# A change to a kernel

A Trainium2 kernel in raw Bass. Each change is traced through the code before it is run; then its result is given, and at the end why.

## The inputs

From the reference program:

~~~python
kernel_name = 'mk_vit_tower_d1_tok_img1024_r4_7b8331'
~~~

The reference program's inputs, by name, type and shape:

~~~text
x: float32 [8, 512, 256, 4]
L0_tok_weight: float32 [256, 4]
L0_tok_weighted_sum: float32 [256, 256]
L0_attn_qkv_w: float32 [768, 256]
L0_attn_qkv_b: float32 [768]
L0_attn_out_w: float32 [256, 256]
L0_attn_out_b: float32 [256]
L0_ffn_Wg: float32 [256, 8]
L0_ffn_bg: float32 [8]
L0_ffn_W1: float32 [8, 256, 1024]
L0_ffn_b1: float32 [8, 1024]
L0_ffn_W2: float32 [8, 1024, 256]
L0_ffn_b2: float32 [8, 256]
~~~

## The kernel

This version passes the check below. Parts that the changes do not touch are left out, as marked.

~~~python
from contextlib import ExitStack
import concourse.bass as bass
from concourse import mybir
F32 = mybir.dt.float32
F32R = mybir.dt.float32r
F16 = mybir.dt.float16
I32 = mybir.dt.int32
ALU = mybir.AluOpType
ACT = mybir.ActivationFunctionType
AX = mybir.AxisListType
P = 128
BATCHES = 8
TOKENS = 512
TT = TOKENS // P
D = 256
DK = D // P
TAPS = 4
XK = D * TAPS // P
HEADS = 16
HD = D // HEADS
GROUPS = HEADS // 4
QKV = 3 * D
EXPERTS = 8
HIDDEN = 1024
HM = HIDDEN // P
CHUNKS = EXPERTS * HM
LAG = 3
HBUFS = 4
UNITS = GROUPS * TT
LN_EPS = 1e-5
NORM_EPS = 1e-12
SCORE_SCALE = HD ** -0.5
ONE_BITS = 127 << 23
EXPONENT = 0x7F800000
RSQRT_GUESS = 0x5F1FFFF9
FIRST_STEP = 0.703952253
FIRST_GAP = 2.38924456
THIRD = 0.375
TOP = 2.0 ** 14
FLOOR = 2.0 ** -40
def attention_order(alone=False, first_ffn=False):
# ... lines 42 to 44 left out
    mix, unit = (FIRST_MIX, [u - 0.6 * sooner for u in UNIT]) if first_ffn else (LATER_MIX, LATER_UNIT)
# ... lines 46 to 50 left out
    steps += [(mix[TT - 1] + 0.5, "ln1", 0), (norm, "qk_norm", 0), (20.0 if later else 24.0, "out_bias", 0)]
    if alone:
        early = ["mix_weights 0", "split_half 0", "mix_weights 1", "split_half 1", "split 1", "split 2",
                 "projections 0", "mix 0", "split 3", "mix 1", "ln1_half 0", "mix 2", "mix 3", "ln1_turn 0", "ln1_turn 1",
                 "ln1_half 1", "qkv 0", "rotate 0", "ln1_turn 2", "qkv 1", "rotate 1", "ln1_turn 3", "qkv 2",
                 "rotate 2", "qkv 3", "rotate 3", "qk_norm 0", "unit 0", "unit 1", "stack 0", "unit 2", "stack 1",
                 "key_turn 0", "key_copy 0", "unit 3", "stack 2", "key_turn 1", "key_copy 1", "stack 3", "key_turn 2",
                 "key_copy 2", "key_turn 3", "key_copy 3", "projections 1"]
        steps = [(0.1 * k, name.split()[0], int(name.split()[1])) for k, name in enumerate(early)]
        steps.append((30.0, "out_bias", 0))
    first, pace, behind = (LATER_FIRST, LATER_PACE, 1.5) if later else (25.6, PACE, 0)
# ... lines 62 to 85 left out
PACE = 0.66
LATER_MIX = [None, None, 0.6, 2.1]
LATER_TURN, LATER_GAP, LATER_NORM = 4.6, 1.45, 11.0
LATER_UNIT = [12.8, 14.1, 15.4, 16.7]
LATER_FIRST, LATER_PACE = 20.2, 0.82
FIRST_MIX = [3.6, 4.3, 5.2, 6.3]
FIRST_ATT = [0.0, 1.7, 2.5, 3.4]
UNIT = [18.55, 19.4, 20.2, 21.0]
PIECES = 4
def bodies():
# ... lines 96 to 99 left out
        at = {2: (None, -7.5, -3.55, -3.5, 0.2, 0.9, 3.2, 3.9),
              3: (-3.8, -1.85, 0.2, 4.5, 4.7, 5.3, 5.9, 6.5),
              6: (0.6, 2.0, 3.2, 3.5, 4.3, 5.0, 5.7, 6.4)}.get(e, (0.6, 2.0, 3.7, 3.9, 4.4, 5.0, 5.7, 6.4))
# ... lines 103 to 120 left out
            while waiting and waiting[0][0] < c + 1:
                order.append(waiting.pop(0)[1:])
        return order
    between = {("scores", 0): [("v_max", 0), ("maxima", 0), ("maxima", 1), ("reduce", 0), ("scales", 0),
                               ("parts", 0), ("parts", 1), ("parts", 2), ("parts", 3)],
               ("scores", 12): [("maxima", 2), ("maxima", 3), ("reduce", 1), ("scales", 1), ("parts", 4), ("parts", 5)],
               ("scores", 20): [("parts", 6), ("parts", 7)], ("scores", 28): [("maxima", 4)],
               ("scores", 10): [("stack_b2", 0)],
               ("split_ahead", 0): [("f1", 0), ("f1", 1), ("f1", 2)],
               ("gates_turn", 0): [("f1", 3)]}
# ... lines 131 to 134 left out
def exps_first(order):
    order = list(order)
    for passed, step in (("parts", ("scores",)), ("f1", ("scores", "gates"))):
        for k in range(len(order) - 1):
            if order[k][0] == passed and order[k + 1][0] in step:
                order[k], order[k + 1] = order[k + 1], order[k]
    return order
class Signal:
    def __init__(self, sem, per_batch):
        self.sem, self.per_batch = sem, per_batch
    def at(self, batch, count):
        return batch * self.per_batch + count
def wait(eng, signal, batch, count):
    value = signal.at(batch, count)
    if not (isinstance(value, int) and value <= 0):
        eng.wait_ge(signal.sem, value)
class Chain:
    def __init__(self, sem):
        self.sem, self.count = sem, 0
    def link(self, eng, ins):
        ins.then_inc(self.sem, 1)
        self.count += 1
        eng.wait_ge(self.sem, self.count)
def build(nc, x_t, mix_w, mix_sum_t, qkv_w_t, qkv_b, out_w_t, out_b, gate_w, gate_b, w1, b1_t, w2, b2,
          rope_cos, rope_sin, unit, out):
    first_order, second_order, merged, last_order = bodies()
    w1_parts = nc.dram_tensor("w1_parts", [EXPERTS, P, 2, DK, HIDDEN], F16, kind="Internal").ap()
    w2_parts = nc.dram_tensor("w2_parts", [EXPERTS, P, 2, HM, D], F16, kind="Internal").ap()
    with ExitStack() as ctx:
        def sb(name, shape, dt=F32):
            return ctx.enter_context(nc.sbuf_tensor(name, shape, dt))
        def bank(name):
            return ctx.enter_context(nc.psum_tensor(name, [P, 512], F32))
        def two_banks(name):
            return ctx.enter_context(nc.psum_tensor(name, [P, 2, 512], F32))
        def sem(name):
            return ctx.enter_context(nc.semaphore(name))
        def signal(name, per_batch):
            return Signal(sem(name), per_batch)
        ident = sb("ident", [P, P])
        mix = sb("mix", [P, 2, XK, D], F32R)
        qkvw = sb("qkvw", [P, 2, DK, QKV], F32R)
        outw = sb("outw", [P, 2, DK, D], F32R)
        qkvb = sb("qkvb", [P, QKV])
# ... lines 179 to 193 left out
        resid = sb("resid", [P, TT, D])
        normed = sb("normed", [P, TT, D])
        turned_h = sb("turned_h", [P, 2, DK, P], F32R)
        turned_l = sb("turned_l", [P, 2, DK, P], F32R)
        qk = sb("qk", [P, TT, 2 * D])
        tmp_a = sb("tmp_a", [P, 2 * D])
        tmp_b = sb("tmp_b", [P, 2 * D])
        stack = sb("stack", [P, 2, HEADS, 4, HD], F16)
        qt = sb("qt", [P, HEADS // 2, TOKENS], F16)
        kt = sb("kt", [P, HEADS // 2, TOKENS], F16)
        v16 = sb("v16", [P, 2, TT, HEADS, 2, HD], F16)
        v32 = v16[:].rearrange("p a t h s d -> p (a t h s d)").bitcast(F32)\
# ... lines 206 to 223 left out
        squares = [probs[0][:, t, :] for t in range(TT)]
# ... lines 225 to 228 left out
        mean = sb("mean", [P, TT])
# ... lines 230 to 232 left out
        y1 = sb("y1", [P, TT * 2 * HEADS])
# ... lines 234 to 241 left out
        wg3 = sb("wg3", [P, TT, 3, EXPERTS], F32R)
        turned_gates = sb("turned_gates", [P, TOKENS], F32R)
# ... lines 244 to 249 left out
        hl = [sb(f"hl{i}", [P, TOKENS], F16) for i in range(HBUFS)]
# ... lines 251 to 253 left out
        pow2 = sb("pow2", [P, 2])
        inv2 = sb("inv2", [P, 2])
        scl = sb("scl", [P, 2])
        vmx = sb("vmx", [P, DK])
        vmxr = sb("vmxr", [P, DK])
        vbound = sb("vbound", [P, 2])
        vscl = sb("vscl", [P, 2])
        both_s = two_banks("bank_s")
        bank_s = [both_s[:, i, :] for i in range(2)]
        bank_m = bank("bank_m")
        bank_o = bank("bank_o")
        both_h = two_banks("bank_h")
        bank_h = [both_h[:, i, :] for i in range(2)]
        bank_f = [bank(f"bank_f{i}") for i in range(2)]
        turn_ps = bank_m[:, :].rearrange("p (k t) -> p k t", t=P)
        tile_ps = [b[:, 0:DK * P].rearrange("p (k t) -> p k t", t=P) for b in (bank_m, bank_o)]
        consts_in = sem("consts_in")
        pool_consts = sem("pool_consts")
        rope_in = sem("rope_in")
        rope_apart = sem("rope_apart")
        qk_apart = sem("qk_apart")
        b2_in = sem("b2_in")
# ... lines 276 to 279 left out
        v_max = sem("v_max")
# ... lines 281 to 286 left out
        maxima = sem("maxima")
        maxima_all = sem("maxima_all")
        maxima_summed = sem("maxima_summed")
        scales = sem("scales")
# ... lines 291 to 302 left out
        resid_out = signal("resid_out", TT)
        ln1_out = signal("ln1_out", TT)
# ... lines 305 to 309 left out
        qkv_out = signal("qkv_out", TT)
        v_out = signal("v_out", TT)
        v_biased = sem("v_biased")
        squared = signal("squared", TT)
        summed = signal("summed", TT)
        qk_unit = signal("qk_unit", TT)
        stack_hi = signal("stack_hi", 2 * TT)
        stack_ready = signal("stack_ready", 2 * TT)
        keys_turned = sem("keys_turned")
        stack_turned = [signal(f"stack_turned{a}", 16 * TT) for a in range(2)]
        scored = signal("scored", 4 * UNITS)
        exped = signal("exped", 2 * UNITS)
        halved = signal("halved", 2 * UNITS)
# ... lines 323 to 342 left out
        att_v = Chain(sem("att_v"))
# ... lines 344 to 353 left out
        def sums_bank(e):
            return (bank_o if e == EXPERTS - 1 else bank_m)[:, 0:3]
        def x_rows(b, t):
            return spare_w1[:, t - 2] if b == 0 and t >= 2 else xraw[t % 2]
        def x_parts(b, t, half):
            return odd_x[half] if b == 0 and t % 2 else (xh[:, half_x[half]], xl[:, half_x[half]])
        def x_landed(eng, b, t):
            if b == 0 and t >= 2:
                eng.wait_ge(x_first[t - 2], 16)
            else:
                wait(eng, x_in[t % 2], b, 16 * (t // 2 + 1) - (16 if b else 0))
        def x_free(eng, b, t, half):
            back = 2 if b == 0 else 1
            if t >= back or b:
                wait(eng, x_used, b, 2 * (t - back) + half + 1)
        def score_banks(n, alone):
            return both_h if alone and n % 2 else both_s
        def qkv_banks(t, alone):
            return bank_h if alone and t % 2 else bank_s
        def key_bank(t):
            return bank_f[t % 2][:, :].bitcast(F16).rearrange("p (h t) -> p h t", t=P)
        def stack_of(b, t):
            if t < 2:
                return stacks[t]
            return more_stacks[:, t - 2] if b == 0 else spare_stacks[t - 2]
        def stack_slots(b, t, a):
            stack_t = stack_of(b, t)
            high, low = ((stack_t[:, 0, :, 0:4:2, :], stack_t[:, 0, :, 1:4:2, :]) if a == 0 else
                         (stack_t[:, 1, :, 0:2, :], stack_t[:, 1, :, 2:4, :]))
            values = units_at[:, t % 2, a * D:(a + 1) * D].rearrange("p (h d) -> p h d", d=HD)
            return high, low, values.unsqueeze(2).broadcast_to([P, HEADS, 2, HD])
        def piece(p, part):
            half, quarter = divmod(p % PIECES, PIECES // 2)
            w = (w2s if half else w1s)[p // PIECES % 2]
            cut = slice(1024 * quarter, 1024 * (quarter + 1))
            return (w[:, part].rearrange("p k n -> p (k n)")[:, cut],
                    raw[:, 2048 * half:2048 * (half + 1)][:, cut], scl[:, half:half + 1])
        def run(eng, steps):
            def ordered(steps_):
                return exps_first(steps_) if eng is nc.scalar else steps_
            for stage, n in ordered(first_order):
                steps(stage, n, 0 if stage == "f1" else None, 0)
            for stage, n in ordered(second_order):
                steps(stage, n, 0, 1)
            for i in range(1, BATCHES - 1):
                for stage, n in ordered(merged):
                    steps(stage, n, i, i + 1)
            for stage, n in last_order:
                steps(stage, n, BATCHES - 1, None)
        taps = raw[:, 0:TAPS * D].rearrange("p (t o) -> p t o", t=TAPS)
        sums = raw[:, TAPS * D:(TAPS + DK) * D].rearrange("p (k o) -> p k o", k=DK)
# ... lines 405 to 414 left out
        def split_pairs(eng, out_ap, in_ap):
            return eng.tensor_copy(out_ap.rearrange("p (h s f) -> p h s f", s=2, f=HD // 2),
                                   in_ap.rearrange("p (h f s) -> p h s f", s=2, f=HD // 2))
        def make_mix(eng, half):
            rows = made.rearrange("p (k o) -> p k o", o=D)
            eng.wait_ge(mix_in[0], 32)
            if half:
                eng.wait_ge(mix_in[1], 16)
            for k in range(XK)[half_x[half]]:
                ins = eng.tensor_tensor(rows[:, k, :], sums[:, k % DK, :], taps[:, k // DK, :], ALU.mult)
            ins.then_inc(mix_made[half], 1)
        @block.sync
        def _(sp):
            def load_x(b, tiles):
                for t in tiles:
                    if b:
                        wait(sp, x_lo, b, 2 * (t - 1))
                        wait(sp, x_hi, b, 2 * (t - 1))
                    sp.dma_start(x_rows(b, t)[:], x_t[b * TT + t])\
                        .then_inc(x_first[t - 2] if b == 0 and t >= 2 else x_in[t % 2].sem, 16)
# ... lines 435 to 454 left out
            def load_raw_w1(e):
                if e:
                    sp.wait_ge(parts_lo, PIECES * (e - 1) + PIECES // 2)
                else:
                    sp.wait_ge(set_lo, 2)
                sp.dma_start(raw[:, 0:2048].rearrange("p (k n) -> p k n", k=DK),
                             w1[e].rearrange("(k p) n -> p k n", p=P)).then_inc(raw_in[0], 16)
            def load_raw_w2(e):
                if e:
                    sp.wait_ge(parts_lo, PIECES * e)
                sp.dma_start(raw[:, 2048:4096].rearrange("p (k n) -> p k n", k=HM),
                             w2[e].rearrange("(k p) n -> p k n", p=P)).then_inc(raw_in[1], 16)
            def load_raw(e):
                load_raw_w1(e)
                load_raw_w2(e)
            def store_parts(e):
                sp.wait_ge(parts_hi, PIECES * (e + 1))
                sp.wait_ge(parts_lo, PIECES * (e + 1))
                sp.dma_start(w1_parts[e], w1s[e % 2][:]).then_inc(parts_out[e % 2], 16)
                sp.dma_start(w2_parts[e], w2s[e % 2][:]).then_inc(parts_out[e % 2], 16)
            def load_expert(b, e):
                s = e % 2
                wait(sp, z_ready, b, HM * (e - 1))
                sp.dma_start(w1s[s][:], w1_parts[e]).then_inc(w1_in[s].sem, 16)
                wait(sp, f2_done, b, HM * (e - 1))
                sp.dma_start(w2s[s][:], w2_parts[e]).then_inc(w2_in[s].sem, 16)
            def turn_stacks(b, tiles):
                for t in tiles:
                    for a in range(2 if b else 1):
                        wait(sp, stack_ready, b, 2 * t + a + 1)
                        if t == 0:
                            wait(sp, scored, b, 0)
                        else:
                            wait(sp, stack_turned[a], b, 16 * t)
                        sp.dma_start_transpose((qt, kt)[a][:, :, t * P:(t + 1) * P],
                                               stack_of(b, t)[:, a].rearrange("p h s d -> p (h s d)"))\
                          .then_inc(stack_turned[a].sem, 16)
            def store(b):
                for half in range(2):
                    tiles = slice(TT // 2 * half, TT // 2 * (half + 1))
                    wait(sp, acc_done, b, EXPERTS * TT - TT // 2 * (1 - half))
                    sp.dma_start(out[b].rearrange("(t p) d -> p t d", p=P)[:, tiles], accs[b % 2][:, tiles])\
                      .then_inc(stored.sem, 16)
            load_raw_w2(0)
            load_raw_w1(0)
            load_x(1, [0, 1])
            turn_stacks(0, range(TT))
            load_raw(1)
            store_parts(0)
            load_raw(2)
# ... lines 505 to 539 left out
        def _(pool):
            def steps(stage, n, fb, ab):
                if stage == "f1" and fb == 0:
                    wait(pool, h_hi, fb, 2 * (n + 1))
                    wait(pool, f2_done, fb, n - HBUFS + 1)
                    pool.tensor_tensor(hl[n % HBUFS][:], h32[n % 2][:], hh[n % HBUFS][:], ALU.subtract)\
                        .then_inc(h_lo.sem, 1)
                elif stage == "projections" and n == 1:
                    for t in range(TT):
                        wait(pool, v_out, ab, t + 1)
                        pool.tensor_tensor(v32[:, t, :, 0, :], v32[:, t, :, 0, :],
                                           qkvb[:, 2 * D:QKV].rearrange("p (h d) -> p h d", d=HD), ALU.add)\
                            .then_inc(v_biased, 1)
                elif stage == "v_scaled":
                    wait(pool, weighed, 1, UNITS)
                    pool.wait_ge(maxima_summed, EXPERTS - 2)
                    pool.memset(v16[:, 0, :, :, 1, :], 1.0)
                    pool.memset(v16[:, 1, :, :, 1, :], 0.0).then_inc(v_filled, 1)
                elif stage == "v_max":
                    pool.wait_ge(v_max, 1)
                    pool.partition_all_reduce(vmxr[:], vmx[:], P, bass.bass_isa.ReduceOp.max).then_inc(v_max_all, 1)
                elif stage == "reduce":
                    pool.wait_ge(maxima, 3 * (n + 1))
                    if n:
                        pool.wait_ge(scales, n)
                    pool.partition_all_reduce(mxr[:], mx[:], P, bass.bass_isa.ReduceOp.max).then_inc(maxima_all, 1)
                elif stage == "out_bias":
                    wait(pool, ln1_out, ab, TT)
                    if fb is None:
                        wait(pool, scored, ab, 2)
                    pool.tensor_tensor(resid[:], resid[:], outb[:].unsqueeze(1).broadcast_to([P, TT, D]),
                                       ALU.add).then_inc(resid_biased.sem, 1)
            pool.memset(v32[:, :, :, 1, :], 1.0).then_inc(pool_consts, 1)
            pool.wait_ge(proj_in[0], 16)
            for k in range(DK):
                ins = split_pairs(pool, qk[:, k, :], apart[:, k, 0:2 * D])
            ins.then_inc(qk_apart, 1)
            pool.wait_ge(rope_in, 16 * 3)
            split_pairs(pool, qkvb[:, 0:2 * D], raw_bias)
            for dst, src in ((cos, raw_cos), (sin, raw_sin)):
                ins = split_pairs(pool, dst[:].rearrange("p t d -> p (t d)"), src)
            ins.then_inc(rope_apart, 1)
            pool.wait_ge(consts_in, 16 * 6)
            pool.tensor_copy(hl[0][:, 0:P], ident[:]).then_inc(pool_consts, 1)
            run(pool, steps)
        @block.scalar
        def _(act):
            def copy(out_ap, in_ap):
                return act.activation(out_ap, in_ap, ACT.Copy)
            def split_x(b, t, halves):
                x_landed(act, b, t)
                for half in halves:
                    x_free(act, b, t, half)
                    copy(x_parts(b, t, half)[0], x_rows(b, t)[:, half_x[half]]).then_inc(x_hi.sem, 1)
            def steps(stage, n, fb, ab):
# ... lines 595 to 604 left out
                elif stage == "projections":
                    act.wait_ge(proj_in[n], 16)
                    if n == 0:
                        copy(qkvw[:, 0, :, 2 * D:QKV], apart[:, :, 2 * D:QKV])
                        act.wait_ge(qk_apart, 1)
                        copy(qkvw[:, 0, :, 0:2 * D], qk[:, 0:DK, :]).then_inc(set_hi, 1)
                    else:
                        copy(outw[:, 0].rearrange("p k n -> p (k n)"), raw_out).then_inc(set_hi, 1)
                elif stage == "mix" and fb is None:
                    wait(act, x_used, ab, 2 * (n + 1))
                    copy(resid[:, n, :], bank_s[n % 2][:, 0:D]).then_inc(resid_out.sem, 1)
                elif stage == "qkv" and fb is None:
                    wait(act, qkv_done, ab, n + 1)
                    if n == 0:
                        act.wait_ge(pool_consts, 1)
                    copy(v32[:, n, :, 0, :],
                         qkv_banks(n, True)[1][:, 0:D].rearrange("p (h d) -> p h d", d=HD)).then_inc(v_out.sem, 1)
                elif stage == "ln1_turn":
                    wait(act, ln1_turned, ab, n + 1)
                    if n >= 2:
                        wait(act, qkv_done, ab, n - 1)
                    wait(act, projected, ab, 0)
                    copy(turned_h[:, n % 2], tile_ps[n % 2]).then_inc(ln1_hi.sem, 1)
                elif stage == "rotate":
                    wait(act, qkv_out, ab, n + 1)
                    wait(act, weighed, ab, 0)
                    act.activation(squares[n], qk[:, n, :], ACT.Square).then_inc(squared.sem, 1)
                elif stage == "stack":
                    wait(act, qk_unit, ab, n + 1)
                    for a in range(2):
                        wait(act, weighed, ab, 0)
                        high, _, unit_qk = stack_slots(ab, n, a)
                        copy(high, unit_qk).then_inc(stack_hi.sem, 1)
                elif stage == "key_copy":
                    act.wait_ge(keys_turned, n + 1)
                    copy(kt[:, :, n * P:(n + 1) * P], key_bank(n)).then_inc(stack_turned[1].sem, 16)
                elif stage == "scores":
                    u, half = divmod(n, 2)
                    if ab < 2:
                        terms = probs[u % 2][:, 2 * half:2 * half + 2, :]
# ... lines 645 to 701 left out
        def _(pe):
            def parts(out_ap, high, low, w, lo_w, start=True, stop=True):
                n = len(high)
                for k in range(n):
                    pe.matmul(out_ap, high[k], w[k], start=start and k == 0, stop=False, skip_group_check=True)
                    pe.matmul(out_ap, high[k], lo_w[k], start=False, stop=False, skip_group_check=True)
                    last = pe.matmul(out_ap, low[k], w[k], start=False, stop=stop and k == n - 1,
                                     skip_group_check=True)
                return last
            def turn(signal_, t, source):
                for k in range(DK):
                    last = pe.transpose(tile_ps[t % 2][:, k, :], source(k), ident[:])
                last.then_inc(signal_.sem, 1)
            def steps(stage, n, fb, ab):
                if stage == "mix_ahead":
                    if ab + 1 < BATCHES:
                        steps("mix", n, fb, ab + 1)
                elif stage == "mix":
                    wait(pe, mixed_out, ab, n - 1)
                    wait(pe, resid_out, ab, n - 1)
                    if ab > 1 and n < 2:
                        wait(pe, h2_out, ab, 0)
                    elif ab == 1 and n < 2 or ab > 1:
                        wait(pe, accn_ready, ab, 0)
                    for half in range(2):
# ... lines 727 to 732 left out
                        last = parts(bank_s[n % 2][:, 0:D], [high[:, k % (XK // 2), :] for k in ks], [low[:, k % (XK // 2), :] for k in ks],
                                     [mix[:, 0, k, :] for k in ks], [mix[:, 1, k, :] for k in ks],
                                     start=half == 0, stop=half == 1)
                        last.then_inc(x_used.sem, 1)
                elif stage == "ln1_turn":
                    wait(pe, ln1_out, ab, n + 1)
                    if n >= 2:
                        wait(pe, ln1_lo, ab, n - 1)
                    elif n == 1:
                        wait(pe, ln2_wide, ab, 0)
                    else:
                        wait(pe, gt_out, ab, 0)
                        if ab == 1:
                            pe.wait_ge(scales, 3)
                    if n == 0 and fb is None:
                        pe.wait_ge(consts_in, 16 * 6)
                    turn(ln1_turned, n, lambda k: normed[:, n, k * P:(k + 1) * P])
                elif stage == "qkv":
# ... lines 751 to 757 left out
                    elif fb is not None:
                        wait(pe, qkv_out, ab, n)
                        wait(pe, v_out, ab, n)
                    at_qk, at_v = qkv_banks(n, fb is None)
# ... lines 762 to 765 left out
                    high = [turned_h[:, n % 2, k, :] for k in range(DK)]
                    low = [turned_l[:, n % 2, k, :] for k in range(DK)]
                    parts(at_qk[:, :], high, low, [qkvw[:, 0, k, 0:2 * D] for k in range(DK)],
                          [qkvw[:, 1, k, 0:2 * D] for k in range(DK)])
                    last = parts(at_v[:, 0:D], high, low, [qkvw[:, 0, k, 2 * D:QKV] for k in range(DK)],
                                 [qkvw[:, 1, k, 2 * D:QKV] for k in range(DK)])
                    last.then_inc(qkv_done.sem, 1)
                elif stage == "key_turn":
                    if n == 0:
                        pe.wait_ge(pool_consts, 2)
                    else:
                        wait(pe, stack_turned[1], ab, 16 * (n - 1))
                    wait(pe, stack_ready, ab, 2 * n + 2)
                    for h in range(HEADS // 2):
                        last = pe.transpose(key_bank(n)[:, h, :],
                                            stack_of(ab, n)[:, 1, 2 * h:2 * h + 2].rearrange("p h s d -> p (h s d)"),
                                            hl[0][:, 0:P])
                    last.then_inc(keys_turned, 1)
                elif stage == "scores":
                    (g, tile), half = divmod(n // 2, TT), n % 2
                    if n == 0:
                        for turned in stack_turned:
                            wait(pe, turned, ab, 16 * TT)
                        wait(pe, qkv_out, ab, TT)
                        wait(pe, v_out, ab, TT)
                    wait(pe, exped, ab, n - (1 if fb is None else 0))
                    for j in range(2):
                        h = 4 * g + 2 * half + j
                        lo = 64 * j
                        pe.matmul(score_banks(n, fb is None)[:, j, :], kt[lo:lo + 64, h // 2, tile * P:(tile + 1) * P],
                                  qt[lo:lo + 64, h // 2, :], start=True, stop=True).then_inc(scored.sem, 1)
                elif stage == "weigh":
                    g, tile = divmod(n, TT)
# ... lines 799 to 842 left out
                elif stage == "project":
# ... lines 844 to 849 left out
                    last = parts(bank_s[n % 2][:, 0:D], [turned_h[:, n % 2, k, :] for k in range(DK)],
                                 [turned_l[:, n % 2, k, :] for k in range(DK)], [outw[:, 0, k, :] for k in range(DK)],
                                 [outw[:, 1, k, :] for k in range(DK)])
                    last.then_inc(projected.sem, 1)
                elif stage == "ln2_turn":
                    wait(pe, ln2_out, ab, n + 1)
                    wait(pe, att_lo, ab, TT)
                    if n >= 2:
# ... lines 858 to 937 left out
        def _(dve):
# ... lines 939 to 951 left out
            def norm_scale(tiles, of):
                st, g, m, v = of[:, tiles], gap[:, tiles], mean[:, tiles], var[:, tiles]
                dve.tensor_tensor(g, st[:, :, 0, 1], st[:, :, 1, 1], ALU.subtract)
                dve.tensor_tensor(m, st[:, :, 0, 1], st[:, :, 1, 1], ALU.add)
                att_v.link(dve, dve.tensor_tensor(v, st[:, :, 0, 2], st[:, :, 1, 2], ALU.add))
                dve.tensor_scalar(m, m, 0.5, None, ALU.mult)
                dve.tensor_scalar(v, v, 1.0 / D, LN_EPS, ALU.mult, ALU.add)
                att_v.link(dve, dve.scalar_tensor_tensor(g, g, 0.25, g, ALU.mult, ALU.mult))
                att_v.link(dve, dve.tensor_tensor(v, v, g, ALU.add))
                rsqrt(v, tiles)
            def split_x(b, t, halves):
                x_landed(dve, b, t)
                for half in halves:
                    high, low = x_parts(b, t, half)
                    wait(dve, x_hi, b, 2 * t + half + 1)
                    x_free(dve, b, t, half)
                    dve.tensor_tensor(low, x_rows(b, t)[:, half_x[half]], high.bitcast(F32), ALU.subtract)\
                        .then_inc(x_lo.sem, 1)
            def relu_low(fb, n):
                if fb == 1 and n == 0:
                    wait(dve, h_lo, fb, 0)
                wait(dve, h_hi, fb, 2 * (n + 1))
                wait(dve, f2_done, fb, n - HBUFS + 1)
                dve.tensor_tensor(hl[n % HBUFS][:], h32[n % 2][:], hh[n % HBUFS][:], ALU.subtract)\
                   .then_inc(h_lo.sem, 1)
            def steps(stage, n, fb, ab):
# ... lines 978 to 1009 left out
                elif stage == "mix":
# ... lines 1011 to 1014 left out
                    else:
                        dve.tensor_copy(resid[:, n, :], bank_s[n % 2][:, 0:D]).then_inc(resid_out.sem, 1)
                    dve.bn_stats(mixed_stats[:, n].rearrange("p h s -> p (h s)"), mixed)\
                       .then_inc(mixed_out.sem, 1)
                elif stage == "ln1":
# ... lines 1020 to 1022 left out
                    for t in range(TT):
                        dve.tensor_scalar(normed[:, t, :], resid[:, t, :], mean[:, t:t + 1], y1[:, t:t + 1],
                                          ALU.subtract, ALU.mult).then_inc(ln1_out.sem, 1)
                elif stage == "ln1_half":
                    wait(dve, mixed_out, ab, TT // 2 * (n + 1))
                    norm_scale(slice(TT // 2 * n, TT // 2 * (n + 1)), mixed_stats)
                    wait(dve, resid_out, ab, TT // 2 * (n + 1))
                    for t in range(TT // 2 * n, TT // 2 * (n + 1)):
                        dve.tensor_scalar(normed[:, t, :], resid[:, t, :], mean[:, t:t + 1], y1[:, t:t + 1],
                                          ALU.subtract, ALU.mult).then_inc(ln1_out.sem, 1)
                elif stage == "ln1_turn":
                    if n == 0 and fb is None:
                        dve.wait_ge(consts_in, 16 * 6)
                    wait(dve, ln1_hi, ab, n + 1)
                    if n >= 2:
# ... lines 1038 to 1041 left out
                elif stage == "qkv":
# ... lines 1043 to 1046 left out
                    if n == 0 and ab == 0:
                        dve.wait_ge(rope_apart, 1)
                        dve.wait_ge(set_lo, 3)
                    dve.tensor_tensor(qk[:, n, :], at_qk[:, :], qkvb[:, 0:2 * D], ALU.add).then_inc(qkv_out.sem, 1)
                    if ab >= 2:
                        values = tmp_b[:, 0:D]
                        wait(dve, summed, ab, n)
# ... lines 1054 to 1060 left out
                                          qkvb[:, 2 * D:QKV].rearrange("p (h d) -> p h d", d=HD), ALU.add)\
                           .then_inc(v_out.sem, 1)
                elif stage == "rotate":
                    row = qk[:, n, :]
                    wait(dve, qkv_out, ab, n + 1)
                    if ab >= 2:
                        wait(dve, v_out, ab, n + 1)
                    dve.tensor_tensor(tmp_a[:].rearrange("p (h d) -> p h d", d=HD),
                                      row.rearrange("p (h d) -> p h d", d=HD),
                                      cos[:, n, :].unsqueeze(1).broadcast_to([P, 2 * HEADS, HD]), ALU.mult)
                    pairs = row.rearrange("p (h s f) -> p h s f", s=2, f=HD // 2)
                    swapped = tmp_b[:].rearrange("p (h s f) -> p h s f", s=2, f=HD // 2)
                    sines = sin[:, n, :].rearrange("p (s f) -> p s f", s=2)
                    for side in range(2):
                        s = sines[:, side].unsqueeze(1).broadcast_to([P, 2 * HEADS, HD // 2])
                        ins = dve.tensor_tensor(swapped[:, :, side], pairs[:, :, 1 - side], s, ALU.mult)
                    att_v.link(dve, ins)
                    wait(dve, squared, ab, n + 1)
                    dve.tensor_tensor(row, tmp_a[:], tmp_b[:], ALU.add)
                    dve.tensor_reduce(ss[:, n, :], squares[n].rearrange("p (h d) -> p h d", d=HD), AX.X, ALU.add)\
                       .then_inc(summed.sem, 1)
                elif stage == "qk_norm":
# ... lines 1083 to 1086 left out
                elif stage == "unit":
                    wait(dve, weighed, ab, 0)
                    if n >= 2:
                        wait(dve, stack_ready, ab, 2 * (n - 1))
                    scale = y1[:, n * 2 * HEADS:(n + 1) * 2 * HEADS].unsqueeze(2)\
                        .broadcast_to([P, 2 * HEADS, HD])
# ... lines 1093 to 1095 left out
                elif stage == "stack":
                    wait(dve, qk_unit, ab, n + 1)
                    for a in range(2):
                        high, low, unit_qk = stack_slots(ab, n, a)
                        wait(dve, stack_hi, ab, 2 * n + a + 1)
                        dve.tensor_tensor(low, unit_qk, high, ALU.subtract).then_inc(stack_ready.sem, 1)
                elif stage == "halves":
                    u, half = divmod(n, 2)
                    high, low = (halves[u % 2][:, part, 2 * half:2 * half + 2, :] for part in range(2))
                    wait(dve, weighed, ab, u - 1)
                    wait(dve, exped, ab, n + 1)
                    half_v.link(dve, dve.tensor_copy(high, exps[n % 3]))
                    dve.tensor_tensor(low, exps[n % 3], high, ALU.subtract).then_inc(halved.sem, 1)
                elif stage == "out_turn":
                    wait(dve, o_turned, ab, n + 1)
                    rows = bank_m[:, :].rearrange("p (t j d) -> p t j d", t=TT, j=4)
                    att_v.link(dve, dve.reciprocal(rc[:], rows[:, :, :, HD]))
# ... lines 1113 to 1234 left out
            def stack_b2():
                dve.wait_ge(b2_in, 16 * 3)
                dve.wait_ge(consts_in, 16 * 6)
                b2_made.link(dve, dve.tensor_copy(b2sb[:], b2raw[:]))
                dve.tensor_reduce(b2low[:], ident[0:3 * EXPERTS, 2 * EXPERTS:3 * EXPERTS], AX.X, ALU.add)
                b2_made.link(dve, dve.scalar_tensor_tensor(b2raw[:], b2sb[:].bitcast(F32), -2.0, b2raw[:],
                                                           ALU.mult, ALU.add))
                b2_made.link(dve, dve.scalar_tensor_tensor(b2sb[:], b2raw[:], b2low[:], b2sb[:].bitcast(F32),
                                                           ALU.mult, ALU.add))
# ... lines 1244 to 1264 left out
_OUTS = [((8, 512, 256), "float32")]
def _rope_tables(np):
    pos = np.arange(TOKENS, dtype=np.float32)
    half = HD // 2
    inv = (np.float32(1.0) / np.power(np.float32(2500), np.arange(half, dtype=np.float32) / np.float32(half)))
    theta = (pos[:, None] * inv.astype(np.float32)[None, :]).astype(np.float32)
    s, c = np.sin(theta), np.cos(theta)
    cos = np.repeat(c, 2, axis=1)
    sin = np.stack([-s, s], axis=-1).reshape(TOKENS, HD)
    return [np.ascontiguousarray(a.reshape(TT, P, HD).transpose(1, 0, 2)).astype(np.float32) for a in (cos, sin)]
def kernel(**inputs):
# ... lines 1276 to 1302 left out
    for name, a in laid.items():
        a = _np.ascontiguousarray(a)
        arrays[f"in_{name}_dram"] = a
        args.append(nc.dram_tensor(f"in_{name}_dram", a.shape, _mybir.dt.from_np(a.dtype), kind="ExternalInput").ap())
    for n, (shape, dtype) in enumerate(_OUTS):
        dt = _mybir.dt.from_np(_np.dtype(dtype))
        args.append(nc.dram_tensor(f"out_{n}_dram", shape, dt, kind="ExternalOutput").ap())
# ... lines 1310 to 1314 left out
~~~

## The check

Each version is built for the chip and then run in the instruction-level simulator with its race detector on. The run must end, and the outputs must be finite and agree with the reference within bounds. A version can fail by a data race, a semaphore race, a deadlock, NaN or inf, wrong values, a read of memory that it has not written, or a refusal by the build. The simulator fills memory that was never written with NaN and refuses most reads of bytes that still belong to an earlier tile. The race detector takes semaphore waits and drains, with what follows from them, as order. Queue order serves between TensorE's matmuls and transposes, except in the row-tile case below; on another engine it does not order a compute instruction's write after an earlier compute instruction's read, whatever the distance. It also counts as data races, when nothing orders them, two engines on one PSUM bank and 32-partition quadrant, reads included; two matmuls from different row tiles of one tiling mode into one bank and quadrant; and two Pool instructions in which different Q7 cores both read or both write the same 16 partitions, the cores being counted from each operand's start partition. A wait on an engine's compute instruction covers its earlier compute instructions. Most reads of SBUF or PSUM bytes last written under another tensor's name are refused, padding included.

## Change 1, to the kernel above

~~~diff
--- before.py
+++ after.py
@@ -51,11 +51,11 @@
     steps += [(mix[TT - 1] + 0.5, "ln1", 0), (norm, "qk_norm", 0), (20.0 if later else 24.0, "out_bias", 0)]
     if alone:
         early = ["mix_weights 0", "split_half 0", "mix_weights 1", "split_half 1", "split 1", "split 2",
-                 "projections 0", "mix 0", "split 3", "mix 1", "ln1_half 0", "mix 2", "mix 3", "ln1_turn 0", "ln1_turn 1",
-                 "ln1_half 1", "qkv 0", "rotate 0", "ln1_turn 2", "qkv 1", "rotate 1", "ln1_turn 3", "qkv 2",
+                 "projections 0", "mix 0", "split 3", "mix 1", "ln1_half 0", "mix 2", "ln1_apply 0", "mix 3",
+                 "ln1_turn 0", "ln1_turn 1", "ln1_half 1", "ln1_apply 1", "qkv 0", "rotate 0", "ln1_turn 2", "qkv 1", "rotate 1", "ln1_turn 3", "qkv 2",
                  "rotate 2", "qkv 3", "rotate 3", "qk_norm 0", "unit 0", "unit 1", "stack 0", "unit 2", "stack 1",
-                 "key_turn 0", "key_copy 0", "unit 3", "stack 2", "key_turn 1", "key_copy 1", "stack 3", "key_turn 2",
-                 "key_copy 2", "key_turn 3", "key_copy 3", "projections 1"]
+                 "key_turn 0", "key_copy 0", "unit 3", "stack 2", "query_turn 2", "stack 3", "query_copy 2",
+                 "query_turn 3", "query_copy 3", "projections 1", "key_turn 1", "key_copy 1"]
         steps = [(0.1 * k, name.split()[0], int(name.split()[1])) for k, name in enumerate(early)]
         steps.append((30.0, "out_bias", 0))
     first, pace, behind = (LATER_FIRST, LATER_PACE, 1.5) if later else (25.6, PACE, 0)
@@ -121,10 +121,12 @@
             while waiting and waiting[0][0] < c + 1:
                 order.append(waiting.pop(0)[1:])
         return order
-    between = {("scores", 0): [("v_max", 0), ("maxima", 0), ("maxima", 1), ("reduce", 0), ("scales", 0),
+    between = {("scores", 1): [("key_turn", 2), ("key_copy", 2)],
+               ("scores", 3): [("key_turn", 3), ("key_copy", 3)],
+               ("scores", 0): [("v_max", 0), ("maxima", 0), ("maxima", 1), ("reduce", 0), ("scales", 0),
                                ("parts", 0), ("parts", 1), ("parts", 2), ("parts", 3)],
-               ("scores", 12): [("maxima", 2), ("maxima", 3), ("reduce", 1), ("scales", 1), ("parts", 4), ("parts", 5)],
-               ("scores", 20): [("parts", 6), ("parts", 7)], ("scores", 28): [("maxima", 4)],
+               ("scores", 15): [("maxima", 2), ("maxima", 3), ("reduce", 1), ("scales", 1), ("parts", 4), ("parts", 5)],
+               ("scores", 23): [("parts", 6), ("parts", 7)], ("scores", 31): [("maxima", 4)],
                ("scores", 10): [("stack_b2", 0)],
                ("split_ahead", 0): [("f1", 0), ("f1", 1), ("f1", 2)],
                ("gates_turn", 0): [("f1", 3)]}
@@ -254,6 +256,7 @@
         pow2 = sb("pow2", [P, 2])
         inv2 = sb("inv2", [P, 2])
         scl = sb("scl", [P, 2])
+        shift = sb("shift", [P, TT])
         vmx = sb("vmx", [P, DK])
         vmxr = sb("vmxr", [P, DK])
         vbound = sb("vbound", [P, 2])
@@ -269,6 +272,7 @@
         tile_ps = [b[:, 0:DK * P].rearrange("p (k t) -> p k t", t=P) for b in (bank_m, bank_o)]
         consts_in = sem("consts_in")
         pool_consts = sem("pool_consts")
+        idle_tile = sem("idle_tile")
         rope_in = sem("rope_in")
         rope_apart = sem("rope_apart")
         qk_apart = sem("qk_apart")
@@ -316,6 +320,11 @@
         stack_hi = signal("stack_hi", 2 * TT)
         stack_ready = signal("stack_ready", 2 * TT)
         keys_turned = sem("keys_turned")
+        queries_turned = sem("queries_turned")
+        shifted = sem("shifted")
+        bias_hi = sem("bias_hi")
+        bias_lo = sem("bias_lo")
+        rotated = sem("rotated")
         stack_turned = [signal(f"stack_turned{a}", 16 * TT) for a in range(2)]
         scored = signal("scored", 4 * UNITS)
         exped = signal("exped", 2 * UNITS)
@@ -372,6 +381,8 @@
             return bank_h if alone and t % 2 else bank_s
         def key_bank(t):
             return bank_f[t % 2][:, :].bitcast(F16).rearrange("p (h t) -> p h t", t=P)
+        def query_bank(t):
+            return (bank_m, bank_o)[t % 2][:, :].bitcast(F16).rearrange("p (h t) -> p h t", t=P)
         def stack_of(b, t):
             if t < 2:
                 return stacks[t]
@@ -498,7 +509,7 @@
             load_raw_w2(0)
             load_raw_w1(0)
             load_x(1, [0, 1])
-            turn_stacks(0, range(TT))
+            turn_stacks(0, range(TT // 2))
             load_raw(1)
             store_parts(0)
             load_raw(2)
@@ -569,6 +580,7 @@
                         wait(pool, scored, ab, 2)
                     pool.tensor_tensor(resid[:], resid[:], outb[:].unsqueeze(1).broadcast_to([P, TT, D]),
                                        ALU.add).then_inc(resid_biased.sem, 1)
+            pool.memset(hl[1][:], 0.0).then_inc(idle_tile, 1)
             pool.memset(v32[:, :, :, 1, :], 1.0).then_inc(pool_consts, 1)
             pool.wait_ge(proj_in[0], 16)
             for k in range(DK):
@@ -613,19 +625,28 @@
                 elif stage == "mix" and fb is None:
                     wait(act, x_used, ab, 2 * (n + 1))
                     copy(resid[:, n, :], bank_s[n % 2][:, 0:D]).then_inc(resid_out.sem, 1)
+                    if n == 1:
+                        act.wait_ge(consts_in, 16 * 6)
+                        act.activation(wg3[:, 0, 0, 0:1], ident[:, 0:1], ACT.Identity, bias=ident[:, 32:33])
+                        act.wait_ge(rope_apart, 1)
+                        copy(turned_gates[:], qkvb[:, 0:2 * D]).then_inc(bias_hi, 1)
                 elif stage == "qkv" and fb is None:
                     wait(act, qkv_done, ab, n + 1)
-                    if n == 0:
-                        act.wait_ge(pool_consts, 1)
+                    act.activation(squares[n], qkv_banks(n, True)[0][:, :], ACT.Square).then_inc(squared.sem, 1)
                     copy(v32[:, n, :, 0, :],
                          qkv_banks(n, True)[1][:, 0:D].rearrange("p (h d) -> p h d", d=HD)).then_inc(v_out.sem, 1)
+                elif stage == "ln1_apply":
+                    act.wait_ge(shifted, n + 1)
+                    for t in range(TT // 2 * n, TT // 2 * (n + 1)):
+                        act.activation(normed[:, t, :], resid[:, t, :], ACT.Identity, bias=shift[:, t:t + 1],
+                                       scale=y1[:, t:t + 1]).then_inc(ln1_out.sem, 1)
                 elif stage == "ln1_turn":
                     wait(act, ln1_turned, ab, n + 1)
                     if n >= 2:
                         wait(act, qkv_done, ab, n - 1)
                     wait(act, projected, ab, 0)
                     copy(turned_h[:, n % 2], tile_ps[n % 2]).then_inc(ln1_hi.sem, 1)
-                elif stage == "rotate":
+                elif stage == "rotate" and fb is not None:
                     wait(act, qkv_out, ab, n + 1)
                     wait(act, weighed, ab, 0)
                     act.activation(squares[n], qk[:, n, :], ACT.Square).then_inc(squared.sem, 1)
@@ -638,6 +659,10 @@
                 elif stage == "key_copy":
                     act.wait_ge(keys_turned, n + 1)
                     copy(kt[:, :, n * P:(n + 1) * P], key_bank(n)).then_inc(stack_turned[1].sem, 16)
+                elif stage == "query_copy" and n == 2:
+                    wait(act, stack_turned[0], ab, 16)
+                    act.wait_ge(queries_turned, 1)
+                    copy(qt[:, :, n * P:(n + 1) * P], query_bank(n)).then_inc(stack_turned[0].sem, 16)
                 elif stage == "scores":
                     u, half = divmod(n, 2)
                     if ab < 2:
@@ -708,6 +733,9 @@
                     last = pe.matmul(out_ap, low[k], w[k], start=False, stop=stop and k == n - 1,
                                      skip_group_check=True)
                 return last
+            def idle_products(count, bank_=bank_f[0]):
+                for _ in range(count):
+                    pe.matmul(bank_[:, :], hl[1][:, 0:P], hl[1][:, :], start=True, stop=True, skip_group_check=True)
             def turn(signal_, t, source):
                 for k in range(DK):
                     last = pe.transpose(tile_ps[t % 2][:, k, :], source(k), ident[:])
@@ -717,6 +745,9 @@
                     if ab + 1 < BATCHES:
                         steps("mix", n, fb, ab + 1)
                 elif stage == "mix":
+                    if n == 0 and fb is None:
+                        pe.wait_ge(idle_tile, 1)
+                        idle_products(20)
                     wait(pe, mixed_out, ab, n - 1)
                     wait(pe, resid_out, ab, n - 1)
                     if ab > 1 and n < 2:
@@ -734,6 +765,8 @@
                                      [mix[:, 0, k, :] for k in ks], [mix[:, 1, k, :] for k in ks],
                                      start=half == 0, stop=half == 1)
                         last.then_inc(x_used.sem, 1)
+                    if n == TT - 1 and fb is None:
+                        idle_products(4)
                 elif stage == "ln1_turn":
                     wait(pe, ln1_out, ab, n + 1)
                     if n >= 2:
@@ -766,10 +799,16 @@
                     high = [turned_h[:, n % 2, k, :] for k in range(DK)]
                     low = [turned_l[:, n % 2, k, :] for k in range(DK)]
                     parts(at_qk[:, :], high, low, [qkvw[:, 0, k, 0:2 * D] for k in range(DK)],
-                          [qkvw[:, 1, k, 0:2 * D] for k in range(DK)])
+                          [qkvw[:, 1, k, 0:2 * D] for k in range(DK)], stop=fb is not None)
+                    if fb is None:
+                        pe.wait_ge(bias_lo, 1)
+                        pe.matmul(at_qk[:, :], wg3[:, 0, 0, 0:1].broadcast_to([P, P]), turned_gates[:, :], start=False,
+                                  stop=True, skip_group_check=True)
                     last = parts(at_v[:, 0:D], high, low, [qkvw[:, 0, k, 2 * D:QKV] for k in range(DK)],
                                  [qkvw[:, 1, k, 2 * D:QKV] for k in range(DK)])
                     last.then_inc(qkv_done.sem, 1)
+                    if fb is None:
+                        idle_products(1 if n < TT - 1 else 16)
                 elif stage == "key_turn":
                     if n == 0:
                         pe.wait_ge(pool_consts, 2)
@@ -781,11 +820,25 @@
                                             stack_of(ab, n)[:, 1, 2 * h:2 * h + 2].rearrange("p h s d -> p (h s d)"),
                                             hl[0][:, 0:P])
                     last.then_inc(keys_turned, 1)
+                    if n == 0:
+                        idle_products(4, bank_f[1])
+                elif stage == "query_turn":
+                    wait(pe, stack_ready, ab, 2 * n + 1)
+                    for h in range(HEADS // 2):
+                        last = pe.transpose(query_bank(n)[:, h, :],
+                                            stack_of(ab, n)[:, 0, 2 * h:2 * h + 2].rearrange("p h s d -> p (h s d)"),
+                                            hl[0][:, 0:P])
+                    last.then_inc(queries_turned, 1)
+                    if n == 2:
+                        idle_products(2, bank_f[1])
                 elif stage == "scores":
                     (g, tile), half = divmod(n // 2, TT), n % 2
+                    if fb is None and g == 0 and half == 0:
+                        wait(pe, stack_turned[1], ab, 16 * (tile + 1))
                     if n == 0:
-                        for turned in stack_turned:
-                            wait(pe, turned, ab, 16 * TT)
+                        wait(pe, stack_turned[0], ab, 16 * TT)
+                        if fb is not None:
+                            wait(pe, stack_turned[1], ab, 16 * TT)
                         wait(pe, qkv_out, ab, TT)
                         wait(pe, v_out, ab, TT)
                     wait(pe, exped, ab, n - (1 if fb is None else 0))
@@ -851,6 +904,8 @@
                                  [turned_l[:, n % 2, k, :] for k in range(DK)], [outw[:, 0, k, :] for k in range(DK)],
                                  [outw[:, 1, k, :] for k in range(DK)])
                     last.then_inc(projected.sem, 1)
+                    if n == TT - 1 and fb is None:
+                        idle_products(16)
                 elif stage == "ln2_turn":
                     wait(pe, ln2_out, ab, n + 1)
                     wait(pe, att_lo, ab, TT)
@@ -1023,13 +1078,17 @@
                     for t in range(TT):
                         dve.tensor_scalar(normed[:, t, :], resid[:, t, :], mean[:, t:t + 1], y1[:, t:t + 1],
                                           ALU.subtract, ALU.mult).then_inc(ln1_out.sem, 1)
+                elif stage == "ln1_apply" and n == 0:
+                    dve.wait_ge(bias_hi, 1)
+                    low_row = turned_gates[32:33, :]
+                    dve.tensor_tensor(low_row, qkvb[32:33, 0:2 * D], low_row.bitcast(F32), ALU.subtract)\
+                       .then_inc(bias_lo, 1)
                 elif stage == "ln1_half":
                     wait(dve, mixed_out, ab, TT // 2 * (n + 1))
                     norm_scale(slice(TT // 2 * n, TT // 2 * (n + 1)), mixed_stats)
-                    wait(dve, resid_out, ab, TT // 2 * (n + 1))
-                    for t in range(TT // 2 * n, TT // 2 * (n + 1)):
-                        dve.tensor_scalar(normed[:, t, :], resid[:, t, :], mean[:, t:t + 1], y1[:, t:t + 1],
-                                          ALU.subtract, ALU.mult).then_inc(ln1_out.sem, 1)
+                    cut = slice(TT // 2 * n, TT // 2 * (n + 1))
+                    dve.scalar_tensor_tensor(shift[:, cut], mean[:, cut], -1.0, y1[:, cut], ALU.mult, ALU.mult)\
+                       .then_inc(shifted, 1)
                 elif stage == "ln1_turn":
                     if n == 0 and fb is None:
                         dve.wait_ge(consts_in, 16 * 6)
@@ -1047,7 +1106,9 @@
                     if n == 0 and ab == 0:
                         dve.wait_ge(rope_apart, 1)
                         dve.wait_ge(set_lo, 3)
-                    dve.tensor_tensor(qk[:, n, :], at_qk[:, :], qkvb[:, 0:2 * D], ALU.add).then_inc(qkv_out.sem, 1)
+                    if fb is not None:
+                        dve.tensor_tensor(qk[:, n, :], at_qk[:, :], qkvb[:, 0:2 * D], ALU.add)\
+                           .then_inc(qkv_out.sem, 1)
                     if ab >= 2:
                         values = tmp_b[:, 0:D]
                         wait(dve, summed, ab, n)
@@ -1061,22 +1122,34 @@
                                           qkvb[:, 2 * D:QKV].rearrange("p (h d) -> p h d", d=HD), ALU.add)\
                            .then_inc(v_out.sem, 1)
                 elif stage == "rotate":
-                    row = qk[:, n, :]
-                    wait(dve, qkv_out, ab, n + 1)
+                    row = source = qk[:, n, :]
+                    if fb is None:
+                        source = qkv_banks(n, True)[0][:, :]
+                        wait(dve, squared, ab, n + 1)
+                        if n:
+                            dve.wait_ge(rotated, n)
+                    else:
+                        wait(dve, qkv_out, ab, n + 1)
                     if ab >= 2:
                         wait(dve, v_out, ab, n + 1)
                     dve.tensor_tensor(tmp_a[:].rearrange("p (h d) -> p h d", d=HD),
-                                      row.rearrange("p (h d) -> p h d", d=HD),
+                                      source.rearrange("p (h d) -> p h d", d=HD),
                                       cos[:, n, :].unsqueeze(1).broadcast_to([P, 2 * HEADS, HD]), ALU.mult)
-                    pairs = row.rearrange("p (h s f) -> p h s f", s=2, f=HD // 2)
+                    pairs = source.rearrange("p (h s f) -> p h s f", s=2, f=HD // 2)
                     swapped = tmp_b[:].rearrange("p (h s f) -> p h s f", s=2, f=HD // 2)
                     sines = sin[:, n, :].rearrange("p (s f) -> p s f", s=2)
                     for side in range(2):
                         s = sines[:, side].unsqueeze(1).broadcast_to([P, 2 * HEADS, HD // 2])
                         ins = dve.tensor_tensor(swapped[:, :, side], pairs[:, :, 1 - side], s, ALU.mult)
-                    att_v.link(dve, ins)
+                    if fb is None:
+                        ins.then_inc(qkv_out.sem, 1)
+                        wait(dve, qkv_out, ab, n + 1)
+                    else:
+                        att_v.link(dve, ins)
                     wait(dve, squared, ab, n + 1)
-                    dve.tensor_tensor(row, tmp_a[:], tmp_b[:], ALU.add)
+                    ins = dve.tensor_tensor(row, tmp_a[:], tmp_b[:], ALU.add)
+                    if fb is None:
+                        ins.then_inc(rotated, 1)
                     dve.tensor_reduce(ss[:, n, :], squares[n].rearrange("p (h d) -> p h d", d=HD), AX.X, ALU.add)\
                        .then_inc(summed.sem, 1)
                 elif stage == "qk_norm":
@@ -1106,6 +1179,10 @@
                     wait(dve, exped, ab, n + 1)
                     half_v.link(dve, dve.tensor_copy(high, exps[n % 3]))
                     dve.tensor_tensor(low, exps[n % 3], high, ALU.subtract).then_inc(halved.sem, 1)
+                elif stage == "query_copy" and n == 3:
+                    wait(dve, stack_turned[0], ab, 16)
+                    dve.wait_ge(queries_turned, 2)
+                    dve.tensor_copy(qt[:, :, n * P:(n + 1) * P], query_bank(n)).then_inc(stack_turned[0].sem, 16)
                 elif stage == "out_turn":
                     wait(dve, o_turned, ab, n + 1)
                     rows = bank_m[:, :].rearrange("p (t j d) -> p t j d", t=TT, j=4)
~~~

### Trace

1. The diff, hunk by hunk.
- `early`: adds `ln1_apply 0/1`, `query_turn 2/3`, `query_copy 2/3`; `key_turn 1`, `key_copy 1` go last.
- `between`: `key_turn`/`key_copy` 2 and 3 sit at scores 1 and 3; parts steps shift.
- New SBUF `shift` [128, 4]; semaphores `idle_tile`, `queries_turned`, `shifted`, `bias_hi`, `bias_lo`, `rotated`.
- `query_bank(t)`: `bank_m` or `bank_o` as F16.
- SP: `turn_stacks(0, ...)` covers tiles 0 and 1 only.
- Pool: first instruction zeroes `hl[1]`.
- ACT: writes `wg3[:, 0, 0, 0:1]` and `turned_gates`; squares from PSUM; drops `wait_ge(pool_consts, 1)`; applies ln1; copies query tile 2.
- PE: `idle_products` into `bank_f[0]`/`bank_f[1]`; bias matmul; `query_turn`; per-tile key waits.
- DVE: low bias row at partition 32; `shift`; rotate from PSUM; copies query tile 3.

2. The dropped `act.wait_ge(pool_consts, 1)`. Is the copy into `v32[:, n, :, 0, :]` still behind Pool's memset of `v32[:, :, :, 1, :]`? Pool runs the memset before the `split_pairs` that increments `qk_apart`. ACT waits `qk_apart >= 1` in `projections 0`, which precedes `qkv 0`. A wait on an engine's compute instruction covers its earlier compute instructions, so that wait closes it.

3. ACT at mix 1. The `wg3` write carries no increment, but the following `copy(turned_gates...)` increments `bias_hi`. DVE waits `bias_hi`, increments `bias_lo`, and PE waits `bias_lo` before the bias matmul, so both operands are ordered. Deadlock? `rope_apart` needs only the DMAs behind `proj_in[0]` and `rope_in`. Values: the column is 1 at partitions 0 and 32, which selects the high row at 0 and the low row at 32; both DVE inputs start at partition 32, one quadrant. The stationary operand is a step-0 broadcast in F32R; the Trainium skill does not say whether a matmul accepts this, so a refusal remains possible but unshown.

4. `ln1_half` and `ln1_apply`. DVE reads `mean[:, cut]` and `y1[:, cut]`. `mean` is covered by the later `att_v.link` calls; `rsqrt` is left out, so the wait after its last `y1` write is not visible; the old code read `y1` at the same place after only a `resid_out` wait. ACT waits `shifted >= n+1`, then reads `resid[:, t, :]`, which ACT itself wrote at mix t, and the old `wait(dve, resid_out, ...)` is gone. Is ACT's own write ordered before its read?
- Apply 0 (tiles 0, 1): `shifted 1` follows DVE's wait on `mixed_out 2`. DVE's mix lines 1011 to 1014 are left out. In the passing code ACT copies `bank_s[n % 2]` into `resid` at mix n and DVE runs `bn_stats` on `mixed`; whether DVE waits for ACT's copy first stands on a line unseen.
- Apply 1 (tiles 2, 3): the same unseen line decides.
No fault can be shown from printed lines here.

5. PSUM in `qkv` for batch 0. ACT squares bank `[0]` after `qkv_done`; DVE reads bank `[0]` only after `squared >= n+1`. ACT's v copy reads bank `[1]`, a different bank. PE's rewrite at qkv 2 of `bank_s[0]` needs `qkv_out 1`; the waits for `fb is None` lie in lines 751 to 757, left out. `qkv_out` now rises on the last PSUM read of rotate n, once per tile, total 4, matching `signal("qkv_out", TT)`. `squared` and `v_out` also stay at 4. Rotate n precedes qkv n+2 in `early`, so no cycle appears. `rotated >= n` guards `tmp_a`/`tmp_b` against the previous add. `qk[:, n, :]` written over Pool's staging: ACT's read of `qk[:, 0:DK, :]` precedes the square, covered by `squared`.

6. Query banks. `query_turn 2` writes `bank_m`, `query_turn 3` writes `bank_o`, formerly `tile_ps` of `ln1_turn` 2 and 3. The readers of `tile_ps` feed qkv 2 and 3, and `stack_ready` follows from those through rotate, `qk_norm`, unit and stack. Ordered by `wait(pe, stack_ready, ab, 2n+1)`.

7. `stack_turned[0]` in batch 0. The increments: SP DMA tile 0 (+16), SP DMA tile 1 (+16, issued after the value reaches 16), ACT copy of tile 2 (+16), DVE copy of tile 3 (+16); total 64, as before. The waits:
- SP, tile 1: `>= 16`. Could ACT's increment meet it? ACT waits `>= 16` itself before copying, so only DMA 0 can bring the first 16. The same holds for DVE.
- PE at scores 0: `>= 64`, needing all four.
No wait stands at 32 or 48 in batch 0, so each wait has one meeting set. The three later increments are mutually unordered, on a semaphore shared between a DMA in flight and two engines. The Trainium skill, "DMA: Bandwidth & Descriptors", warns that sharing a semaphore lets a partial count pass early and advises a dedicated semaphore per DMA; a wait on the full total avoids that early pass. Batch 1: SP waits `scored >= 64` first, which follows scores 0 of batch 0. Closed by the 64.

8. `stack_turned[1]` and key banks. Only ACT increments in batch 0: key copies give 16, 32, 48, 64. Scores n = 0, 2, 4, 6 wait 16, 32, 48, 64. `key_turn 2` waits 16 before rewriting `bank_f[0]`; `key_turn 3` waits 32 for `bank_f[1]`. Placement at scores 1 and 3 comes before scores 4 and 6 whether inserted before or after. `exps_first` swaps only `parts` and `f1`. Are the `between` entries applied to later batches too? `bodies` is partly left out; the existing entries (`v_max`, `reduce 0`) are one-time steps.

9. Idle products. Into `bank_f[0]`: mix 0, mix 3, qkv 0 to 3, all before `key_turn 0` in TensorE order. Into `bank_f[1]`: after `key_turn 0`, while ACT reads `bank_f[0]`, and after `query_turn 2`, both before `key_turn 1`. At project 3, `bank_f[0]` was last read by key copy 2, covered by scores 4's wait of 48. All are full 128-row matmuls, so no row-tile conflict. `hl[1]` reads: ordered by `idle_tile`. Who next writes `hl[1]`? Pool at f1 n=1 after `h_hi`, which follows PE's f1 matmuls. `f1 0..2` sit at `split_ahead 0`; if these precede project 3, the 16 idle matmuls read `hl[1]` unordered with Pool's write. That position is in left-out lines; f1 needs the ln2 output, which follows project 3, so the data flow puts it later.

10. Shifted parts steps. `parts 6, 7` at scores 23 and `maxima 4` at 31 are within 32 scores steps; SP's waits on `parts_lo` keep their counts. `wg3` and `turned_gates` are rewritten only after ln2, behind qkv 3.

11. Weighing. No fault is certain on the printed lines. The riskiest new access is ACT's read of `resid` in `ln1_apply`, closed only by `act.wait_ge(shifted, n + 1)` through DVE's unseen mix wait; next come the shared `stack_turned[0]`, closed by the wait at 64, and the broadcast matmul operand. The version is expected to pass, with a data race the likeliest failure.

Verdict before the run: it passes the check (chance of passing: 62 in 100).

### Result

The version passed the check. It also gave the right result on a Trainium2 chip.

## Why change 1 passed

A near version failed with a data race:

~~~text
PsumBankConflict: PSUM bank conflict (core 0): PE WRITE(bank_s) and the earlier PE WRITE(bank_s) both use PSUM bank 0, partitions 0-31, and nothing orders them: the earlier instruction is PE instruction #131 and engine PE is only synchronized with PE instructions through #122. PSUM collision: two Tensor Engine matmuls from different row tiles (stationary operands at SBUF partitions 0 and 32, tiling mode 32x128) write the same PSUM bank quadrant (partitions 0-127 and 0-127) without ordering. The PE array runs different row tiles of one tiling mode concurrently; on trn2 this is NRT error 1004 (PSUM_COLLISION) at 4 or more fp32 columns per matmul and silently wrong sums at 1-2 columns.
[cut]
~~~

From that version to this one (the hunks that bear on the fault; 3 others are left out):

~~~diff
--- before.py
+++ after.py
@@ -626,6 +627,6 @@
                     copy(resid[:, n, :], bank_s[n % 2][:, 0:D]).then_inc(resid_out.sem, 1)
                     if n == 1:
-                        act.wait_ge(pool_consts, 1)
-                        copy(wg3[:, 0, 0, 0:1], v32[:, 0, 0, 1, 0:1])
+                        act.wait_ge(consts_in, 16 * 6)
+                        act.activation(wg3[:, 0, 0, 0:1], ident[:, 0:1], ACT.Identity, bias=ident[:, 32:33])
                         act.wait_ge(rope_apart, 1)
                         copy(turned_gates[:], qkvb[:, 0:2 * D]).then_inc(bias_hi, 1)
@@ -802,7 +803,6 @@
                     if fb is None:
                         pe.wait_ge(bias_lo, 1)
-                        for row in (0, 32):
-                            pe.matmul(at_qk[:, :], wg3[row:row + 1, 0, 0, 0:1].broadcast_to([1, P]),
-                                      turned_gates[row:row + 1, :], start=False, stop=row == 32, skip_group_check=True)
+                        pe.matmul(at_qk[:, :], wg3[:, 0, 0, 0:1].broadcast_to([P, P]), turned_gates[:, :], start=False,
+                                  stop=True, skip_group_check=True)
                     last = parts(at_v[:, 0:D], high, low, [qkvw[:, 0, k, 2 * D:QKV] for k in range(DK)],
                                  [qkvw[:, 1, k, 2 * D:QKV] for k in range(DK)])
~~~

The most fragile place is the new bias term added into `at_qk` on TensorE. The near version issued two one-row matmuls, `for row in (0, 32)`, with stationary `wg3[row:row + 1, 0, 0, 0:1]`. Both wrote the same bank with no semaphore between them. The message names this pair: row tiles at partitions 0 and 32, tiling mode 32x128, `bank_s`, bank 0.

The rule comes from the message and from the Trainium skill, "PSUM — Partial Sum Buffer", which agree: different row tiles may not write one bank and quadrant at the same time. A collision gives error 1004 at 4 or more columns, and these matmuls write 512. A chip run of the near version is not shown.

This version issues one matmul over all 128 partitions, `pe.matmul(at_qk[:, :], wg3[:, 0, 0, 0:1].broadcast_to([P, P]), turned_gates[:, :], ...)`. With no second row tile, queue order behind `parts` suffices.

The rows are picked by the selector `ident[:, 0:1]` plus `bias=ident[:, 32:33]`, which is 1 at partitions 0 and 32 and 0 elsewhere. It replaced the all-ones column copied from `v32`. The other 126 rows of `turned_gates` are written by ACT's full-partition copy, so the zeros do not meet unwritten bytes. `pe.wait_ge(bias_lo, 1)` orders both operands.

The trace in hindsight. No printed count is false. Step 3 decided it: the selector at partitions 0 and 32, ordered through `bias_hi` and `bias_lo`. It never asked whether the bias matmul crosses row tiles; step 9's "All are full 128-row matmuls" covered only the idle products. Step 11 therefore ranked `resid` riskiest rather than this matmul. Steps 4, 5, 8 and 9 rested on left-out lines (DVE's mix wait, `rsqrt`, PE's qkv waits, `bodies`, the place of f1). The pass settles those orderings for the race detector. The build and the chip result settle that the step-0 F32R stationary operand is accepted and gives right values.

To carry over. When a bias or correction is folded into a PSUM accumulation by small-K matmuls, check the start partitions of their stationary operands: two row tiles of one tiling mode into one bank and quadrant are not ordered by TensorE's queue, whereas one 128-partition matmul with a selector column is.
